# A change to a kernel

A Trainium2 kernel in raw Bass. Each change is traced through the code before it is run; then its result is given, and at the end why.

## The inputs

From the reference program:

~~~python
kernel_name = 'mk_xattn_ffn_d1_seqx_r8_26cd4e'
~~~

The reference program's inputs, by name, type and shape:

~~~text
x: float32 [8, 128, 128]
ctx_1024: float32 [8, 77, 128]
L0_xattn_wq: float32 [128, 128]
L0_xattn_wk: float32 [128, 128]
L0_xattn_wv: float32 [128, 128]
L0_xattn_wproj: float32 [128, 128]
L0_ffn_gate_w: float32 [32, 128]
L0_ffn_gate_bias: float32 [32]
L0_ffn_expert_gate: float32 [32, 64, 128]
L0_ffn_expert_up: float32 [32, 64, 128]
L0_ffn_expert_down: float32 [32, 128, 64]
L0_ffn_shared_gate: float32 [128, 128]
L0_ffn_shared_up: float32 [128, 128]
L0_ffn_shared_down: float32 [128, 128]
~~~

## The kernel

This version passes the check below.

~~~python
from contextlib import ExitStack
import concourse.bass as bass
from concourse import mybir
ALU = mybir.AluOpType
ACT = mybir.ActivationFunctionType
AX = mybir.AxisListType
F32 = mybir.dt.float32
I32 = mybir.dt.int32
BF16 = mybir.dt.bfloat16
F16 = mybir.dt.float16
P = 128
D = 128
B, S, SKV = 8, 128, 77
NH, HD = 16, 8
HALVES = 2
BH = B // HALVES * NH
TOK = B // HALVES * S
KV = B // HALVES * SKV
RR = S // NH
RL = TOK // P
C = D // HD
NKEY = SKV * C
CH = 4
CB = 2
CHUNKS = BH // (CH * CB)
NT = HALVES * CHUNKS
BUF = 3
NE = 32
NG = 4
TOPK = 8
PAIRS = NE // 2
UNITS = PAIRS + 1
ROUTED_SCALING = 2.5
EPS = 1e-5
XSCALE = 4096.0
WSCALE = 16384.0
SCALE = float(HD) ** -0.5
LN4096 = 8.317766166719343
PARTS = 3
ROWS = PARTS * PARTS * HD
VC = 3 * HD + 1
def block_kernel(nc, x, ctxT, wattn, gwT, gbias, eg, eu, ed, cf32, cbf16, cf16, csel, out):
    kd = nc.dram_tensor("kd", (HALVES, PARTS, HD, C, KV), BF16).ap()
    vd = nc.dram_tensor("vd", (B, HD, C, SKV), F32).ap()
    qd = nc.dram_tensor("qd", (HALVES, PARTS, HD, C, TOK), BF16).ap()
    od = nc.dram_tensor("od", (HALVES, C, RR, HD, BH), F32).ap()
    with ExitStack() as ctx:
        def sb(name, shape, dt=F32):
            return ctx.enter_context(nc.sbuf_tensor(name, shape, dt))
        def sem(name):
            return ctx.enter_context(nc.semaphore(name))
        x_sb = sb("x_sb", [P, HALVES, RL, D])
        ctx_sb = sb("ctx_sb", [P, HALVES, KV])
        wat = sb("wat", [P, 4, D])
        gw = sb("gw", [P, NE])
        gb = sb("gb", [P, NE])
        egu = sb("egu", [P, 2, UNITS, P])
        eds = sb("eds", [P, UNITS, P])
        VS = eds[0:B * HD].rearrange("p u m -> p (u m)")[:, 0:NKEY].rearrange("p (c n) -> p c n", c=C)
        cf = sb("cf", [P, P + NG * NG])
        cb = sb("cb", [P, P + CH * SKV], BF16)
        ch = sb("ch", [P, P], F16)
        sel = sb("sel", [3 * NE, PAIRS, P], BF16)
        identf = cf[:, 0:P]
        lower = cf[:, P:P + NG * NG]
        identb = cb[:, 0:P]
        maskneg = cb[:, P:P + CH * SKV]
        wall = sb("wall", [P, 2])
        wpow = sb("wpow", [P, 2])
        wfac = sb("wfac", [P, 2])
        winv = sb("winv", [P, 2])
        wh = sb("wh", [P, 2, UNITS * P], F16)
        wl = sb("wl", [P, 2, UNITS * P], F16)
        wmax = sb("wmax", [P, 2])
        wabs = wl[:, :, :].rearrange("p k n -> p (k n)").bitcast(F32)
        wsc = egu[:, :, :, :].rearrange("p k u m -> p k (u m)")
        stats = sb("stats", [P, HALVES * RL, 6])
        mv = sb("mv", [P, HALVES * RL, 2])
        lnv = sb("lnv", [P, HALVES * RL])
        lni = sb("lni", [P, HALVES * RL], I32)
        lny = sb("lny", [P, HALVES * RL])
        lnt = sb("lnt", [P, HALVES * RL])
        xn = sb("xn", [P, HALVES * RL, D])
        xn2 = xn[:, :, :].rearrange("p (f r) d -> p f r d", f=HALVES)
        y = xn2
        xnT = sb("xnT", [P, HALVES, TOK])
        xn2T = xnT
        xh = sb("xh", [P, HALVES, TOK], F16)
        xl = sb("xl", [P, HALVES, TOK], F16)
        QT = sb("QT", [P, HALVES, PARTS, TOK], BF16)
        KT = sb("KT", [P, HALVES, PARTS, KV], BF16)
        VT = sb("VT", [P, HALVES * KV])
        res = sb("res", [P, HALVES * KV])
        Sm = sb("Sm", [P, BUF, CB, CH, SKV])
        x1 = sb("x1", [P, HALVES, RL, D])
        vres = Sm.rearrange("p b g i j -> p (b g i j)")[:, 0:2 * TOK].rearrange("p (b n) -> p b n", b=2)
        qres = x1[:, 1].rearrange("p l d -> p (l d)")
        QS = sb("QS", [ROWS, HALVES, C * RR, BH], BF16)
        KS = sb("KS", [P, HALVES, C, KV], BF16)
        P32 = KS[:, 0].rearrange("p c n -> p (c n)").bitcast(F32)[:, 0:BUF * CB * CH * SKV]\
            .rearrange("p (b g i j) -> p b g i j", b=BUF, g=CB, i=CH)
        KR = sb("KR", [ROWS, B, NKEY], BF16)
        VR = sb("VR", [B * HD, NKEY])
        VV = sb("VV", [SKV, B * NH, VC], BF16)
        mx = sb("mx", [P, BUF, CB * CH])
        Ph = sb("Ph", [P, BUF, CB, CH, SKV], F16)
        Pl = sb("Pl", [P, BUF, CB, CH, SKV], F16)
        PT = sb("PT", [SKV, 2, 2, CB * CH * P], F16)
        osum = sb("osum", [P, 2, CB * CH, HD])
        oden = sb("oden", [P, 2, CB * CH])
        On = QT[:, :].rearrange("p f a n -> p (f a n)").bitcast(F32)[:, 0:HALVES * HD * BH]\
            .rearrange("p (f e n) -> p f e n", f=HALVES, e=HD)
        CT = sb("CT", [P, HALVES, RR, BH])
        bias12 = sb("bias12", [P, 1])
        wres = sb("wres", [P, RL, NE])
        gs = sb("gs", [P, RL, NE])
        ge = wres
        gsc = sb("gsc", [P, RL, NE])
        th = sb("th", [P, 6, RL * NG * 4])
        grp = sb("grp", [P, RL, NG])
        cmp = sb("cmp", [P, 2, RL, NG, NG])
        gcnt = sb("gcnt", [P, RL, NG])
        msk = sb("msk", [P, RL, NE])
        top8 = sb("top8", [P, RL, 8])
        repl = sb("repl", [P, RL, NE])
        wgt = sb("wgt", [P, RL, NE])
        wsum = sb("wsum", [P, RL])
        w3 = sb("w3", [P, RL, 3, NE], BF16)
        W3T = sb("W3T", [3 * NE, HALVES, TOK], BF16)
        flat = egu[:, :, :, :].rearrange("p k u m -> p (k u m)")
        sg, h1, hw = (flat[:, 2 * TOK * i:2 * TOK * (i + 1)].rearrange("p (b n) -> p b n", b=2) for i in range(3))
        ps = ctx.enter_context(nc.psum_tensor("ps", [P, 8, 512], F32))
        MISC = 7
        s_cf = sem("s_cf")
        s_x = [sem(f"s_x{i}") for i in range(HALVES)]
        s_ctx = sem("s_ctx")
        s_gw = sem("s_gw")
        s_eg = sem("s_eg")
        s_eu = sem("s_eu")
        k_high = sem("k_high")
        k_rest = sem("k_rest")
        k_middle = sem("k_middle")
        s_ed = sem("s_ed")
        s_cb = sem("s_cb")
        consts_set = sem("consts_set")
        k1_ordered = sem("k1_ordered")
        dve = sem("dve")
        wmax_ready = sem("wmax_ready")
        wall_ready = sem("wall_ready")
        wfac_ready = sem("wfac_ready")
        whigh_ready = sem("whigh_ready")
        wlow_ready = sem("wlow_ready")
        xn_ready = sem("xn_ready")
        xnT_psum = sem("xnT_psum")
        xnT_ready = sem("xnT_ready")
        k_psum = sem("k_psum")
        v_psum = sem("v_psum")
        q_psum = sem("q_psum")
        k_split = sem("k_split")
        v_copied = sem("v_copied")
        q_split = sem("q_split")
        k_dram = [sem(f"k_dram{i}") for i in range(HALVES)]
        v_dram = sem("v_dram")
        q_dram = sem("q_dram")
        o_dram = sem("o_dram")
        k_spread = [sem(f"k_spread{i}") for i in range(HALVES)]
        v_spread = sem("v_spread")
        q_spread = [sem(f"q_spread{i}") for i in range(HALVES)]
        c_spread = [sem(f"c_spread{i}") for i in range(HALVES)]
        k_ordered = sem("k_ordered")
        v_ordered = sem("v_ordered")
        vT_psum = sem("vT_psum")
        v_split = sem("v_split")
        scores_ready = sem("scores_ready")
        scores_used = sem("scores_used")
        exps_ready = sem("exps_ready")
        low_ready = sem("low_ready")
        pT_psum = sem("pT_psum")
        pT_high = sem("pT_high")
        pT_low = sem("pT_low")
        pv_ready = sem("pv_ready")
        o_ready = sem("o_ready")
        proj_psum = sem("proj_psum")
        xn2_ready = sem("xn2_ready")
        xn2T_psum = sem("xn2T_psum")
        xn2T_ready = sem("xn2T_ready")
        xlow_ready = sem("xlow_ready")
        logits_psum = sem("logits_psum")
        gscore_ready = sem("gscore_ready")
        w3_ready = sem("w3_ready")
        w3T_psum = sem("w3T_psum")
        w3T_ready = sem("w3T_ready")
        g_psum = sem("g_psum")
        u_psum = sem("u_psum")
        wb_psum = sem("wb_psum")
        silu_ready = sem("silu_ready")
        h_ready = sem("h_ready")
        down_done = sem("down_done")
        y_ready = sem("y_ready")
        s_out = sem("s_out")
        def token_view(t, hf, rh):
            v = t.rearrange("(f n) s d -> f (n s) d", f=HALVES)[hf]
            return v.rearrange("(a h l) d -> h a l d", h=2, l=RL)[rh]
        WN, W_EARLY, WLOW0 = 8, 2, 6
        LOW_ACT = 6
        PER_OP, PER_OP1 = 6, 5
        POST = {0: dict(proj=10, turn=12, logits=13),
                1: dict(proj=2, turn=7, logits=9, w3=15)}
        block = ctx.enter_context(nc.Block())
        @block.sync
        def _(sp):
            def load_rows(hf):
                for rh in range(2):
                    sp.dma_start(x_sb[64 * rh:64 * rh + 64, hf], token_view(x, hf, rh)).then_inc(s_x[hf], 16)
            load_rows(0)
            sp.dma_start(ctx_sb[:, :, :], ctxT).then_inc(s_ctx, 16)
            sp.dma_start(wat[:, :, :], wattn).then_inc(s_ctx, 16)
            sp.dma_start(cf[:, :], cf32).then_inc(s_cf, 16)
            load_rows(1)
            sp.dma_start(egu[:, 0], eg).then_inc(s_eg, 16)
            sp.dma_start(egu[:, 1], eu).then_inc(s_eu, 16)
            sp.dma_start(cb[:, :], cbf16).then_inc(s_cb, 16)
            sp.dma_start(ch[:, :], cf16).then_inc(s_cb, 16)
            sp.wait_ge(k_split, 1)
            for hf in range(HALVES):
                sp.dma_start(kd[hf].rearrange("a e c n -> (e c) a n"), KT[:, hf]).then_inc(k_dram[hf], 16)
            sp.wait_ge(v_copied, 1)
            sp.dma_start(vd.rearrange("b e c n -> (e c) b n"), VT[:, :]).then_inc(v_dram, 16)
            def spread_keys(hf):
                sp.wait_ge(k_dram[hf], 16)
                for i in range(PARTS):
                    sp.dma_start(KS[PARTS * HD * i:PARTS * HD * (i + 1), hf].rearrange("p c n -> p (c n)"),
                                 kd[hf].rearrange("a e c n -> e a (c n)")).then_inc(k_spread[hf], 16)
            def store_queries(hf):
                sp.wait_ge(q_split, hf + 1)
                sp.dma_start(qd[hf].rearrange("a e c n -> (e c) a n"), QT[:, hf]).then_inc(q_dram, 16)
            def spread_queries(hf):
                sp.wait_ge(q_dram, 16 * (hf + 1))
                sp.dma_start(QS[:, hf].rearrange("p c n -> p (c n)"),
                             qd[hf].rearrange("a e c n -> (a e) (c n)").unsqueeze(1)
                             .broadcast_to([PARTS * HD, PARTS, C * TOK])).then_inc(q_spread[hf], 16)
            spread_keys(0)
            store_queries(0)
            sp.wait_ge(v_dram, 16)
            sp.dma_start(VS, vd.rearrange("b e c n -> (b e) c n")).then_inc(v_spread, 16)
            spread_keys(1)
            spread_queries(0)
            store_queries(1)
            spread_queries(1)
            sp.dma_start(gw[:, :], gwT).then_inc(s_gw, 16)
            sp.dma_start(gb[:, :], gbias.partition_broadcast(P)).then_inc(s_gw, 16)
            sp.dma_start(sel[:, :, :], csel).then_inc(s_gw, 16)
            sp.wait_ge(v_ordered, 1)
            sp.dma_start(eds[:, :, :], ed).then_inc(s_ed, 16)
            for hf in range(HALVES):
                sp.wait_ge(o_ready, CHUNKS * (hf + 1))
                sp.dma_start(od[hf].rearrange("c r e n -> (c r) e n"), On[:, hf]).then_inc(o_dram, 16)
                sp.wait_ge(o_dram, 16 * (hf + 1))
                sp.dma_start(CT[:, hf], od[hf].rearrange("c r e n -> e c r n")).then_inc(c_spread[hf], 16)
            for hf in range(HALVES):
                sp.wait_ge(y_ready, hf + 1)
                for rh in range(2):
                    sp.dma_start(token_view(out, hf, rh), y[64 * rh:64 * rh + 64, hf]).then_inc(s_out, 16)
            sp.wait_ge(s_out, 16 * 2 * HALVES)
        def evacuate_low(t, engine, copy):
            engine.wait_ge(pT_psum, t + 1)
            if t >= 2:
                engine.wait_ge(pv_ready, t - 1)
            copy(PT[:, t % 2, 1, :].bitcast(F32), ps[0:SKV, 5, :]).then_inc(pT_low, 1)
        @block.gpsimd
        def _(pool):
            nc.gpsimd.memset(bias12[:, :], LN4096).then_inc(consts_set, 1)
            pool.wait_ge(consts_set, 1)
            nc.gpsimd.memset(VV[:, :, VC - 1:VC], 1.0).then_inc(consts_set, 1)
            pool.wait_ge(wmax_ready, 2)
            nc.gpsimd.partition_all_reduce(wall[:, :], wmax[:, :], P, bass.bass_isa.ReduceOp.max).then_inc(wall_ready, 1)
            pool.wait_ge(wall_ready, 1)
            pool.wait_ge(k_spread[1], 16 * PARTS)
            for t in range(NT):
                pool.wait_ge(exps_ready, t + 1)
                if t:
                    pool.wait_ge(low_ready, t)
                if t >= BUF:
                    pool.wait_ge(pT_psum, t - BUF + 1)
                nc.gpsimd.tensor_tensor(Pl[:, t % BUF], P32[:, t % BUF], Ph[:, t % BUF], ALU.subtract)\
                    .then_inc(low_ready, 1)
                if t < 6:
                    b, a = 4 + t // 3, 26 * (t % 3)
                    e = min(a + 26, SKV)
                    pool.wait_ge(low_ready, t + 1)
                    nc.gpsimd.tensor_copy(KR[:, b, C * a:C * e].rearrange("p (r c) -> p r c", c=C),
                                          KS[0:ROWS, 1, :, SKV * (b - 4) + a:SKV * (b - 4) + e].rearrange("p c r -> p r c"))\
                        .then_inc(k1_ordered, 1)
                    pool.wait_ge(k1_ordered, t + 1)
                if WLOW0 <= t < WLOW0 + WN:
                    f = t - WLOW0
                    a, b = f * UNITS * P // WN, (f + 1) * UNITS * P // WN
                    pool.wait_ge(whigh_ready, f + 1)
                    pool.wait_ge(low_ready, t + 1)
                    nc.gpsimd.tensor_tensor(wl[:, :, a:b], wsc[:, :, a:b], wh[:, :, a:b], ALU.subtract)\
                        .then_inc(wlow_ready, 1)
                    pool.wait_ge(wlow_ready, f + 1)
        @block.scalar
        def _(act):
            def key_order(batches):
                for b in batches:
                    n = SKV * (b % 4)
                    i = nc.scalar.copy(KR[:, b].rearrange("p (r c) -> p r c", c=C),
                                       KS[0:ROWS, b // 4, :, n:n + SKV].rearrange("p c r -> p r c"))
                i.then_inc(k_ordered, 1)
            def exps(t):
                act.wait_ge(scores_used, t + 1)
                if t >= BUF:
                    act.wait_ge(pT_psum, t - BUF + 1)
                    act.wait_ge(low_ready, t - BUF + 1)
                b = t % BUF
                nc.scalar.activation(Ph[:, b], Sm[:, b], ACT.Exp, bias=bias12[:, 0:1], scale=SCALE)
                nc.scalar.activation(P32[:, b], Sm[:, b], ACT.Exp, bias=bias12[:, 0:1], scale=SCALE)\
                    .then_inc(exps_ready, 1)
            def weights_high(f):
                a, b = f * UNITS * P // WN, (f + 1) * UNITS * P // WN
                for k in range(2):
                    nc.scalar.activation(wh[:, k, a:b], wsc[:, k, a:b], ACT.Copy, scale=wfac[:, k:k + 1])
                    i = nc.scalar.activation(wsc[:, k, a:b], wsc[:, k, a:b], ACT.Copy, scale=wfac[:, k:k + 1])
                i.then_inc(whigh_ready, 1)
            def post(hf, at):
                step = POST[hf]
                if at == step["turn"]:
                    act.wait_ge(xn2T_psum, hf + 1)
                    nc.scalar.copy(xn2T[:, hf], ps[:, MISC, :])
                    nc.scalar.mul(xh[:, hf], ps[:, MISC, :], XSCALE).then_inc(xn2T_ready, 1)
                if at == step["logits"]:
                    act.wait_ge(logits_psum, hf + 1)
                    if hf:
                        act.wait_ge(w3_ready, hf)
                    logits = ps[:, MISC, 0:RL * NE].rearrange("p (r e) -> p r e", e=NE)
                    if hf:
                        nc.scalar.activation(gs[:, :, :], logits, ACT.Sigmoid).then_inc(gscore_ready, 1)
                    else:
                        nc.scalar.activation(ge[:, :, :], logits, ACT.Exp, scale=-1.0).then_inc(gscore_ready, 1)
                if at == step.get("w3", NT):
                    act.wait_ge(w3T_psum, hf + 1)
                    nc.scalar.copy(W3T[:, hf], ps[0:3 * NE, MISC, 0:TOK // 2].bitcast(BF16)).then_inc(w3T_ready, 1)
            act.wait_ge(k_psum, 1)
            nc.scalar.copy(KT[:, :, 0], ps[:, 2:4, 0:KV]).then_inc(k_high, 1)
            act.wait_ge(k_rest, 1)
            nc.scalar.copy(KT[:, :, 1], res[:, :].rearrange("p (f n) -> p f n", f=HALVES)).then_inc(k_middle, 1)
            def magnitudes(k, loaded):
                act.wait_ge(loaded, 16)
                if k:
                    act.wait_ge(wmax_ready, 1)
                nc.scalar.activation(wabs, wsc[:, k], ACT.Abs, accum_out=wmax[:, k:k + 1]).then_inc(wmax_ready, 1)
            def rows_turned(hf):
                act.wait_ge(xnT_psum, hf + 1)
                nc.scalar.copy(xnT[:, hf], ps[:, 3 * hf, :]).then_inc(xnT_ready, 1)
            rows_turned(0)
            act.wait_ge(v_psum, 1)
            nc.scalar.copy(VT[:, :].rearrange("p (f n) -> p f n", f=HALVES), ps[:, 4:6, 0:KV]).then_inc(v_copied, 1)
            magnitudes(0, s_eg)
            magnitudes(1, s_eu)
            act.wait_ge(v_spread, 16)
            nc.scalar.copy(VR[:, :].rearrange("p (r c) -> p r c", c=C), VS.rearrange("p c r -> p r c")).then_inc(v_ordered, 1)
            rows_turned(1)
            act.wait_ge(k_spread[0], 16 * PARTS)
            key_order([2, 3])
            act.wait_ge(wfac_ready, 1)
            for f in range(W_EARLY):
                weights_high(f)
            act.wait_ge(consts_set, 1)
            exps(0)
            for t in range(NT):
                if t + 1 < NT:
                    exps(t + 1)
                act.wait_ge(pT_psum, t + 1)
                if t >= 2:
                    act.wait_ge(pv_ready, t - 1)
                nc.scalar.copy(PT[:, t % 2, 0, :].bitcast(F32), ps[0:SKV, 4, :]).then_inc(pT_high, 1)
                if t >= LOW_ACT:
                    evacuate_low(t, act, nc.scalar.copy)
                if t in (1, 3):
                    act.wait_ge(k_spread[1], 16 * PARTS)
                    key_order([6 + t // 2])
                if W_EARLY + t < WN:
                    weights_high(W_EARLY + t)
                post(0, t)
            for hf in range(HALVES):
                for u in range(UNITS):
                    n = hf * UNITS + u
                    act.wait_ge(g_psum, n + 1)
                    if n >= 2:
                        act.wait_ge(h_ready, n - 1)
                    nc.scalar.activation(sg[:, n % 2], ps[:, n % 2, :], ACT.Silu, scale=winv[:, 0:1]).then_inc(silu_ready, 1)
                    if n == 1:
                        post(0, NT)
                    if hf == 0 and u:
                        post(1, u - 1)
        @block.vector
        def _(v):
            steps = [0]
            def link(ins):
                steps[0] += 1
                ins.then_inc(dve, 1)
                v.wait_ge(dve, steps[0])
            def after(ins):
                steps[0] += 1
                n = steps[0]
                ins.then_inc(dve, 1)
                yield
                v.wait_ge(dve, n)
            def row_stats(tiles):
                n = len(tiles)
                for r in range(n):
                    i = nc.vector.bn_stats(stats[:, r], tiles[r])
                    if r % 2:
                        yield from after(i)
                for r in range(n):
                    i = nc.vector.bn_aggr(mv[:, r], stats[:, r])
                yield from after(i)
                var, guess, y, t = lnv[:, 0:n], lni[:, 0:n], lny[:, 0:n], lnt[:, 0:n]
                yield from after(nc.vector.tensor_scalar(var, mv[:, 0:n, 1], EPS, None, ALU.add))
                yield from after(nc.vector.tensor_scalar(guess, var.bitcast(I32), 1, None, ALU.logical_shift_right))
                yield from after(nc.vector.tensor_scalar(y.bitcast(I32), guess, -1.0, 1597463007.0, ALU.mult, ALU.add))
                for _ in range(3):
                    yield from after(nc.vector.tensor_tensor(t, y, y, ALU.mult))
                    yield from after(nc.vector.scalar_tensor_tensor(out=t, in0=t, scalar=-0.5, in1=var, op0=ALU.mult, op1=ALU.mult))
                    yield from after(nc.vector.scalar_tensor_tensor(out=y, in0=t, scalar=1.5, in1=y, op0=ALU.add, op1=ALU.mult))
            def normalise_row(dst, src, r):
                return nc.vector.tensor_scalar(dst, src, mv[:, r, 0:1], lny[:, r:r + 1], ALU.subtract, ALU.mult)
            def split3(hi, mid, lo, src, tmp, done):
                yield from after(nc.vector.tensor_copy(hi, src))
                yield from after(nc.vector.tensor_tensor(tmp, src, hi, ALU.subtract))
                yield from after(nc.vector.tensor_copy(mid, tmp))
                nc.vector.tensor_tensor(lo, tmp, mid, ALU.subtract).then_inc(done, 1)
                yield
            def keys_split():
                rest = res[:, :].rearrange("p (f n) -> p f n", f=HALVES)
                v.wait_ge(k_high, 1)
                nc.vector.tensor_tensor(rest, ps[:, 2:4, 0:KV], KT[:, :, 0], ALU.subtract).then_inc(k_rest, 1)
                yield
                v.wait_ge(k_middle, 1)
                nc.vector.tensor_tensor(KT[:, :, 2], rest, KT[:, :, 1], ALU.subtract).then_inc(k_split, 1)
                yield
            def values_split(bank):
                src = ps[0:SKV, 4 + bank, :].rearrange("p (h b e) -> p h b e", h=NH // 2, b=B)
                part = [VV[:, :].rearrange("p (b h) k -> p h b k", h=NH)[:, NH // 2 * bank:NH // 2 * (bank + 1), :, HD * k:HD * (k + 1)]
                        for k in range(3)]
                tmp = vres[0:SKV, bank].rearrange("p (h b e) -> p h b e", h=NH // 2, b=B)
                yield from split3(part[0], part[1], part[2], src, tmp, v_split)
            def key_order(batches):
                for b in batches:
                    i = nc.vector.tensor_copy(KR[:, b].rearrange("p (r c) -> p r c", c=C),
                                              KS[0:ROWS, 0, :, SKV * b:SKV * (b + 1)].rearrange("p c r -> p r c"))
                i.then_inc(k_ordered, 1)
            def shift(t):
                v.wait_ge(scores_ready, t + 1)
                if t >= BUF:
                    v.wait_ge(exps_ready, t - BUF + 1)
                sc = ps[:, 2 * (t % 2):2 * (t % 2) + 2, 0:CH * SKV].rearrange("p g (i j) -> p g i j", j=SKV)
                m = mx[:, t % BUF].rearrange("p (g i) -> p g i", g=CB)
                link(nc.vector.tensor_reduce(m, sc, axis=AX.X, op=ALU.max))
                nc.vector.tensor_tensor(Sm[:, t % BUF], sc, m.unsqueeze(3).broadcast_to([P, CB, CH, SKV]),
                                        ALU.subtract).then_inc(scores_used, 1)
            def divide(t):
                hf, k = t // CHUNKS, t % CHUNKS
                v.wait_ge(pv_ready, t + 1)
                if t >= 2:
                    v.wait_ge(o_ready, t - 1)
                n = CB * CH
                o = ps[:, 6, 0:32 * n].rearrange("p (i k) -> p i k", k=32)
                s, d = osum[:, t % 2], oden[:, t % 2]
                nc.vector.reciprocal(d, o[:, :, VC - 1])
                link(nc.vector.tensor_reduce(s, o[:, :, 0:3 * HD].rearrange("p i (a e) -> p i e a", a=3), axis=AX.X, op=ALU.add))
                nc.vector.tensor_tensor(On[:, hf, :, n * k:n * (k + 1)].rearrange("p e i -> p i e"), s,
                                        d.unsqueeze(2).broadcast_to([P, n, HD]), ALU.mult).then_inc(o_ready, 1)
            def weight_factors():
                v.wait_ge(wall_ready, 1)
                link(nc.vector.tensor_scalar(wpow[:, :], wall[:, :], 2.0 ** -60, None, ALU.max))
                link(nc.vector.tensor_scalar(wpow[:, :].bitcast(I32), wpow[:, :].bitcast(I32), 0x7F800000, None,
                                             ALU.bitwise_and))
                nc.vector.tensor_scalar(winv[:, :], wpow[:, :], 1.0 / (WSCALE * XSCALE), None, ALU.mult)
                link(nc.vector.reciprocal(wfac[:, :], wpow[:, :]))
                nc.vector.tensor_scalar(wfac[:, :], wfac[:, :], WSCALE, None, ALU.mult).then_inc(wfac_ready, 1)
            def gate_scores(hf):
                v.wait_ge(gscore_ready, hf + 1)
                if hf == 0:
                    yield from after(nc.vector.tensor_scalar(ge[:, :, :], ge[:, :, :], 1.0, None, ALU.add))
                    yield from after(nc.vector.reciprocal(gs[:, :, :], ge[:, :, :]))
                yield from after(nc.vector.tensor_tensor(gsc[:, :, :], gs[:, :, :], gb[:, :].unsqueeze(1).broadcast_to([P, RL, NE]), ALU.add))
                hi = gsc[:, :, :].rearrange("p r (g k) -> p (r g) k", g=NG)
                lo = None
                n = NE // NG // 2
                k = 0
                while n >= 1:
                    a, b = hi[:, :, 0:n], hi[:, :, n:2 * n]
                    nh = th[:, 2 * (k % 2), 0:RL * NG * n].rearrange("p (q n) -> p q n", n=n)
                    nl = th[:, 2 * (k % 2) + 1, 0:RL * NG * n].rearrange("p (q n) -> p q n", n=n)
                    tl = th[:, 4, 0:RL * NG * n].rearrange("p (q n) -> p q n", n=n)
                    tm = th[:, 5, 0:RL * NG * n].rearrange("p (q n) -> p q n", n=n)
                    nc.vector.tensor_tensor(nh, a, b, ALU.max)
                    if lo is None:
                        yield from after(nc.vector.tensor_tensor(nl, a, b, ALU.min))
                    else:
                        nc.vector.tensor_tensor(tl, a, b, ALU.min)
                        yield from after(nc.vector.tensor_tensor(tm, lo[:, :, 0:n], lo[:, :, n:2 * n], ALU.max))
                        yield from after(nc.vector.tensor_tensor(nl, tl, tm, ALU.max))
                    hi, lo = nh, nl
                    n //= 2
                    k += 1
                g3 = grp[:, :, :]
                yield from after(nc.vector.tensor_tensor(g3, hi.rearrange("p (r g) n -> p r (g n)", r=RL),
                                             lo.rearrange("p (r g) n -> p r (g n)", r=RL), ALU.add))
            def gate_weights(hf):
                g3 = grp[:, :, :]
                other = g3.unsqueeze(2).broadcast_to([P, RL, NG, NG])
                own = g3.unsqueeze(3).broadcast_to([P, RL, NG, NG])
                nc.vector.tensor_tensor(cmp[:, 0], other, own, ALU.is_gt)
                yield from after(nc.vector.tensor_tensor(cmp[:, 1], other, own, ALU.is_equal))
                low4 = lower.rearrange("p (i j) -> p i j", i=NG).unsqueeze(1).broadcast_to([P, RL, NG, NG])
                yield from after(nc.vector.tensor_tensor(cmp[:, 1], cmp[:, 1], low4, ALU.mult))
                yield from after(nc.vector.tensor_reduce(gcnt[:, :, :].rearrange("p r g -> p (r g)"),
                                                         cmp[:, :].rearrange("p k r i j -> p (r i) k j"),
                                                         axis=AX.XY, op=ALU.add))
                yield from after(nc.vector.scalar_tensor_tensor(
                    out=msk[:, :, :].rearrange("p r (g k) -> p (r g) k", g=NG),
                    in0=gcnt[:, :, :].rearrange("p r g -> p (r g)").unsqueeze(2).broadcast_to([P, RL * NG, NE // NG]),
                    scalar=1.5, in1=gsc[:, :, :].rearrange("p r (g k) -> p (r g) k", g=NG), op0=ALU.is_lt, op1=ALU.mult))
                for r in range(RL):
                    i = nc.vector.max(top8[:, r], msk[:, r])
                yield from after(i)
                for r in range(RL):
                    i = nc.vector.match_replace(out=repl[:, r], in_to_replace=top8[:, r], in_values=msk[:, r], imm_value=-3.0e38)
                yield from after(i)
                yield from after(nc.vector.tensor_tensor(repl[:, :, :], repl[:, :, :], msk[:, :, :], ALU.not_equal))
                yield from after(nc.vector.tensor_tensor(wgt[:, :, :], gs[:, :, :], repl[:, :, :], ALU.mult))
                yield from after(nc.vector.tensor_reduce(wsum[:, :], wgt[:, :, :], axis=AX.X, op=ALU.add))
                yield from after(nc.vector.tensor_scalar(wsum[:, :], wsum[:, :], 1e-20, 1.0 / ROUTED_SCALING, ALU.add, ALU.mult))
                yield from after(nc.vector.reciprocal(wsum[:, :], wsum[:, :]))
                if hf:
                    v.wait_ge(w3T_psum, hf)
                factor = wsum[:, :].unsqueeze(2).broadcast_to([P, RL, NE])
                nc.vector.tensor_tensor(w3[:, :, 0], wgt[:, :, :], factor, ALU.mult)
                yield from after(nc.vector.tensor_tensor(wgt[:, :, :], wgt[:, :, :], factor, ALU.mult))
                yield from after(nc.vector.tensor_tensor(wres[:, :, :], wgt[:, :, :], w3[:, :, 0], ALU.subtract))
                yield from after(nc.vector.tensor_copy(w3[:, :, 1], wres[:, :, :]))
                nc.vector.tensor_tensor(w3[:, :, 2], wres[:, :, :], w3[:, :, 1], ALU.subtract).then_inc(w3_ready, 1)
            now = [0]
            def from_step(hf, name):
                while now[0] < POST[hf][name] + hf:
                    yield
            def post(hf):
                yield from from_step(hf, "proj")
                v.wait_ge(proj_psum, hf + 1)
                yield from after(nc.vector.tensor_tensor(x1[:, hf].rearrange("p l d -> p (l d)"),
                                                         x_sb[:, hf].rearrange("p l d -> p (l d)"), ps[:, MISC, :], ALU.add))
                yield from row_stats([x1[:, hf, r] for r in range(RL)])
                for r in range(RL):
                    i = normalise_row(xn2[:, hf, r], x1[:, hf, r], r)
                    if r < RL - 1:
                        yield
                i.then_inc(xn2_ready, 1)
                yield
                v.wait_ge(xn2_ready, hf + 1)
                yield from from_step(hf, "turn")
                v.wait_ge(xn2T_ready, hf + 1)
                nc.vector.scalar_tensor_tensor(out=xl[:, hf], in0=ps[:, MISC, :], scalar=XSCALE, in1=xh[:, hf],
                                               op0=ALU.mult, op1=ALU.subtract).then_inc(xlow_ready, 1)
                yield
                yield from from_step(hf, "logits")
                yield from gate_scores(hf)
                yield from gate_weights(hf)
            def all_of(stage):
                for _ in stage:
                    pass
            def some_of(stage, n):
                for _ in range(n):
                    next(stage, None)
            def beside(stage, other):
                for _ in stage:
                    next(other, None)
            def together(*stages):
                while stages:
                    stages = [s for s in stages if next(s, NT) != NT]
            def rows_norm(hf):
                v.wait_ge(s_x[hf], 32)
                if hf:
                    v.wait_ge(xn_ready, hf)
                yield from row_stats([x_sb[:, hf, r] for r in range(RL)])
                for r in range(RL):
                    i = normalise_row(xn[:, RL * hf + r], x_sb[:, hf, r], r)
                i.then_inc(xn_ready, 1)
                yield
            def queries_split(hf):
                v.wait_ge(q_psum, hf + 1)
                yield from split3(QT[:, hf, 0], QT[:, hf, 1], QT[:, hf, 2], ps[:, 6 + hf, :], qres[:, :], q_split)
            all_of(rows_norm(0))
            norm = rows_norm(1)
            beside(keys_split(), norm)
            beside(queries_split(0), norm)
            all_of(norm)
            weight_factors()
            v.wait_ge(k_spread[0], 16 * PARTS)
            key_order([0, 1])
            v.wait_ge(vT_psum, 1)
            together(values_split(0), values_split(1))
            v.wait_ge(v_split, 2)
            shift(0)
            shift(1)
            all_of(queries_split(1))
            stage = post(0)
            for t in range(NT):
                n = PER_OP if t > POST[0]["proj"] else 0
                if t >= 2:
                    if t == 2:
                        v.wait_ge(q_dram, 32)
                    divide(t - 2)
                    some_of(stage, n)
                if t + 2 < NT:
                    shift(t + 2)
                    some_of(stage, n)
                if t < LOW_ACT:
                    evacuate_low(t, v, nc.vector.tensor_copy)
                now[0] = t
                some_of(stage, n)
            divide(NT - 2)
            some_of(stage, PER_OP)
            divide(NT - 1)
            now[0] = NT
            for hf in range(HALVES):
                for u in range(UNITS):
                    m = hf * UNITS + u
                    n = PER_OP1 if hf == 0 and u > POST[1]["proj"] else 0
                    if m == 1:
                        all_of(stage)
                        stage, now[0] = post(1), 0
                    v.wait_ge(silu_ready, m + 1)
                    v.wait_ge(u_psum, m + 1)
                    if m >= 2:
                        v.wait_ge(down_done, m - 1)
                    up_dst = h1 if u else hw
                    i = nc.vector.scalar_tensor_tensor(out=up_dst[:, m % 2], in0=ps[:, 2 + m % 2, :], scalar=winv[:, 1:2],
                                                       in1=sg[:, m % 2], op0=ALU.mult, op1=ALU.mult)
                    if u:
                        part = after(i)
                        next(part)
                        some_of(stage, min(n, 1))
                        next(part, None)
                        v.wait_ge(wb_psum, hf * PAIRS + u)
                        i = nc.vector.tensor_tensor(hw[:, m % 2], h1[:, m % 2], ps[:, 4 + m % 2, :], ALU.mult)
                    i.then_inc(h_ready, 1)
                    now[0] = u
                    some_of(stage, n)
                if hf == 0:
                    now[0] = NT
                    all_of(stage)
                v.wait_ge(down_done, UNITS * (hf + 1))
                nc.vector.tensor_tensor(y[:, hf].rearrange("p l d -> p (l d)"),
                                        x1[:, hf].rearrange("p l d -> p (l d)"), ps[:, 6, :], ALU.add).then_inc(y_ready, 1)
        @block.tensor
        def _(pe):
            mm = nc.tensor.matmul
            pe.wait_ge(s_ctx, 32)
            for hf in range(HALVES):
                i = mm(ps[:, 2 + hf, 0:KV], wat[:, 1], ctx_sb[:, hf], start=True, stop=True)
            i.then_inc(k_psum, 1)
            pe.wait_ge(s_cf, 16)
            def queries(hf):
                pe.wait_ge(xn_ready, hf + 1)
                if hf:
                    pe.wait_ge(k_split, 1)
                for r in range(RL):
                    i = nc.tensor.transpose(ps[:, 3 * hf, P * r:P * (r + 1)], xn[:, RL * hf + r], identf)
                i.then_inc(xnT_psum, 1)
                if hf == 0:
                    for f in range(HALVES):
                        i = mm(ps[:, 4 + f, 0:KV], wat[:, 2], ctx_sb[:, f], start=True, stop=True)
                    i.then_inc(v_psum, 1)
                pe.wait_ge(xnT_ready, hf + 1)
                mm(ps[:, 6 + hf, :], wat[:, 0], xnT[:, hf], start=True, stop=True).then_inc(q_psum, 1)
            def values():
                pe.wait_ge(v_ordered, 1)
                for h in range(NH):
                    i = nc.tensor.transpose(ps[0:SKV, 4 + h // 8, 64 * (h % 8):64 * (h % 8) + 64],
                                            VR[:, SKV * h:SKV * (h + 1)], identf[0:B * HD, 0:B * HD])
                i.then_inc(vT_psum, 1)
            def scores(t):
                hf, k = t // CHUNKS, t % CHUNKS
                if t >= 2:
                    pe.wait_ge(scores_used, t - 1)
                if k == 0:
                    pe.wait_ge(q_spread[hf], 16)
                    pe.wait_ge(k_ordered, 2 + 2 * hf)
                    if hf:
                        pe.wait_ge(k1_ordered, 6)
                for g in range(CB):
                    bank = 2 * (t % 2) + g
                    mm(ps[:, bank, 0:CH * SKV], identb, maskneg, start=True, stop=False)
                    for i in range(CH):
                        n = CH * (CB * k + g) + i
                        h = n % NH
                        last = mm(ps[:, bank, SKV * i:SKV * (i + 1)], QS[:, hf, :, n],
                                  KR[:, hf * (B // HALVES) + n // NH, SKV * h:SKV * (h + 1)], start=False, stop=(i == CH - 1))
                last.then_inc(scores_ready, 1)
            def turn(t):
                pe.wait_ge(low_ready, t + 1)
                if t == 0:
                    pe.wait_ge(v_split, 2)
                if t >= 1:
                    pe.wait_ge(pT_high, t)
                    pe.wait_ge(pT_low, t)
                for part, src in ((0, Ph), (1, Pl)):
                    for q in range(CB * CH):
                        last = nc.tensor.transpose(ps[0:SKV, 4 + part, 64 * q:64 * (q + 1)].bitcast(F16),
                                                   src[:, t % BUF, q // CH, q % CH, :], ch[:, :])
                last.then_inc(pT_psum, 1)
            def weigh(t):
                hf, k = t // CHUNKS, t % CHUNKS
                pe.wait_ge(pT_high, t + 1)
                pe.wait_ge(pT_low, t + 1)
                if t >= 1:
                    pe.wait_ge(o_ready, t)
                else:
                    pe.wait_ge(q_split, 1)
                for q in range(CB * CH):
                    for part in range(2):
                        last = mm(ps[:, 6, 32 * q:32 * q + VC], PT[:, t % 2, part, P * q:P * (q + 1)],
                                  VV[:, CB * CH * t + q, :], start=(part == 0), stop=(part == 1))
                last.then_inc(pv_ready, 1)
            def post(hf, at):
                step = POST[hf]
                if at == step["proj"]:
                    pe.wait_ge(c_spread[hf], 16)
                    for r in range(RL):
                        last = mm(ps[:, MISC, P * r:P * (r + 1)],
                                  CT[:, hf, 2 * r:2 * r + 2, :].rearrange("p r n -> p (r n)"), wat[:, 3],
                                  start=True, stop=True)
                    last.then_inc(proj_psum, 1)
                if at == step["turn"]:
                    pe.wait_ge(xn2_ready, hf + 1)
                    for r in range(RL):
                        last = nc.tensor.transpose(ps[:, MISC, P * r:P * (r + 1)], xn2[:, hf, r], identf)
                    last.then_inc(xn2T_psum, 1)
                if at == step["logits"]:
                    pe.wait_ge(s_gw, 48)
                    pe.wait_ge(xlow_ready, hf + 1)
                    for r in range(RL):
                        last = mm(ps[:, MISC, NE * r:NE * (r + 1)], xn2T[:, hf, P * r:P * (r + 1)], gw[:, :],
                                  start=True, stop=True)
                    last.then_inc(logits_psum, 1)
                if at == step.get("w3", NT):
                    pe.wait_ge(w3_ready, hf + 1)
                    for r in range(RL):
                        last = nc.tensor.transpose(ps[0:3 * NE, MISC, 64 * r:64 * (r + 1)].bitcast(BF16),
                                                   w3[:, r].rearrange("p a e -> p (a e)"), identb)
                    last.then_inc(w3T_psum, 1)
            queries(0)
            values()
            queries(1)
            pe.wait_ge(s_cb, 32)
            for t in range(2):
                scores(t)
            for t in range(NT):
                if t + 2 < NT:
                    scores(t + 2)
                turn(t)
                if t >= 1:
                    weigh(t - 1)
                post(0, t)
            pe.wait_ge(wlow_ready, WN)
            pe.wait_ge(scores_used, NT)
            def up(n):
                hf, u = n // UNITS, (n % UNITS - 1) % UNITS
                if u == PAIRS:
                    pe.wait_ge(xlow_ready, hf + 1)
                for k, ready in ((0, g_psum), (1, u_psum)):
                    if n >= 2:
                        pe.wait_ge(h_ready if k else silu_ready, n - 1)
                    w, wlo = wh[:, k, P * u:P * (u + 1)], wl[:, k, P * u:P * (u + 1)]
                    o = ps[:, 2 * k + n % 2, :]
                    mm(o, w, xh[:, hf], start=True, stop=False)
                    mm(o, w, xl[:, hf], start=False, stop=False)
                    mm(o, wlo, xh[:, hf], start=False, stop=True).then_inc(ready, 1)
            def routing(n):
                hf, u = n // UNITS, n % UNITS - 1
                if u == 0:
                    pe.wait_ge(w3T_ready, hf + 1)
                if n == 1:
                    pe.wait_ge(pT_high, NT)
                    pe.wait_ge(pT_low, NT)
                if u >= 0:
                    mm(ps[:, 4 + n % 2, :], sel[:, u], W3T[:, hf], start=True, stop=True).then_inc(wb_psum, 1)
            def down(n):
                hf, at = n // UNITS, n % UNITS
                u = (at - 1) % UNITS
                pe.wait_ge(h_ready, n + 1)
                if at == 0:
                    if hf:
                        pe.wait_ge(y_ready, hf)
                    else:
                        pe.wait_ge(o_ready, NT)
                for r in range(RL):
                    last = mm(ps[:, 6, P * r:P * (r + 1)], hw[:, n % 2, P * r:P * (r + 1)], eds[:, u],
                              start=(at == 0 and r == 0), stop=(at == UNITS - 1 and r == RL - 1))
                last.then_inc(down_done, 1)
                if hf == 0:
                    post(1, at)
            up(0)
            weigh(NT - 1)
            pe.wait_ge(s_ed, 16)
            for n in range(HALVES * UNITS):
                if n + 1 < HALVES * UNITS:
                    up(n + 1)
                    if n == 0:
                        post(0, NT)
                    routing(n + 1)
                down(n)
def kernel(x, ctx_1024, L0_xattn_wq, L0_xattn_wk, L0_xattn_wv, L0_xattn_wproj, L0_ffn_gate_w, L0_ffn_gate_bias,
           L0_ffn_expert_gate, L0_ffn_expert_up, L0_ffn_expert_down, L0_ffn_shared_gate, L0_ffn_shared_up,
           L0_ffn_shared_down):
    import numpy as np
    import ml_dtypes
    import concourse.bacc as bacc
    from concourse.bass_utils import run_bass_kernel_spmd
    def a(t):
        return np.ascontiguousarray(t)
    x = a(x)
    ctxT = a(np.asarray(ctx_1024).reshape(B * SKV, D).T).reshape(D, HALVES, KV)
    def lane_first(t):
        return t.reshape(D, C, HD).transpose(0, 2, 1).reshape(D, D)
    wattn = [lane_first(np.asarray(w).T) for w in (L0_xattn_wq, L0_xattn_wk, L0_xattn_wv)]
    wattn = a(np.stack(wattn + [lane_first(np.asarray(L0_xattn_wproj)).T], 1))
    gwT = a(np.asarray(L0_ffn_gate_w).T)
    def rows(e, s):
        t = np.concatenate([np.asarray(e).reshape(-1, D), np.asarray(s)], 0)
        return a(t.T.reshape(D, UNITS, P))
    eg = rows(L0_ffn_expert_gate, L0_ffn_shared_gate)
    eu = rows(L0_ffn_expert_up, L0_ffn_shared_up)
    dn = np.concatenate([np.asarray(L0_ffn_expert_down).transpose(0, 2, 1).reshape(-1, D),
                         np.asarray(L0_ffn_shared_down).T], 0)
    ed = a(dn.reshape(UNITS, P, D).transpose(1, 0, 2))
    p = np.arange(P)
    r = p % RR
    query = C * (RL * (r % 2) + r // 2) + p // RR
    neg = np.where(np.arange(SKV)[None, :] > query[:, None], -1e30, 0.0)
    cbf16 = np.concatenate([np.eye(P)] + [neg] * CH, 1).astype(ml_dtypes.bfloat16)
    low = np.tril(np.ones((NG, NG)), -1).reshape(1, -1).repeat(P, 0)
    cf32 = np.concatenate([np.eye(P), low], 1).astype(np.float32)
    cf16 = np.eye(P).astype(np.float16)
    expert = 2 * np.arange(PAIRS)[:, None] + np.arange(P)[None, :] // 64
    csel = np.tile(np.arange(NE)[:, None, None] == expert[None], (3, 1, 1)).astype(ml_dtypes.bfloat16)
    arrays = {"x": x, "ctxT": ctxT, "wattn": wattn, "gwT": gwT, "gbias": a(L0_ffn_gate_bias), "eg": eg, "eu": eu,
              "ed": ed, "cf32": cf32, "cbf16": cbf16, "cf16": cf16, "csel": csel}
    nc = bacc.Bacc("TRN2", target_bir_lowering=False, num_devices=1)
    aps = [nc.dram_tensor(k, t.shape, mybir.dt.from_np(t.dtype), kind="ExternalInput").ap() for k, t in arrays.items()]
    out = nc.dram_tensor("out", (B, S, D), F32, kind="ExternalOutput").ap()
    block_kernel(nc, *aps, out)
    r = run_bass_kernel_spmd(nc, [arrays], core_ids=[0])
    return r.results[0]["out"]
~~~

## The check

Each version is built for the chip and then run in the instruction-level simulator with its race detector on. The run must end, and the outputs must be finite and agree with the reference within bounds. A version can fail by a data race, a semaphore race, a deadlock, NaN or inf, wrong values, a read of memory that it has not written, or a refusal by the build. The simulator fills memory that was never written with NaN and refuses most reads of bytes that still belong to an earlier tile.

## Change 1, to the kernel above

~~~diff
--- before.py
+++ after.py
@@ -93,7 +93,8 @@
         res = sb("res", [P, HALVES * KV])
         Sm = sb("Sm", [P, BUF, CB, CH, SKV])
         x1 = sb("x1", [P, HALVES, RL, D])
-        vres = Sm.rearrange("p b g i j -> p (b g i j)")[:, 0:2 * TOK].rearrange("p (b n) -> p b n", b=2)
+        CT = sb("CT", [P, HALVES, RR, BH])
+        vres = CT.rearrange("p f r n -> p f (r n)")
         qres = x1[:, 1].rearrange("p l d -> p (l d)")
         QS = sb("QS", [ROWS, HALVES, C * RR, BH], BF16)
         KS = sb("KS", [P, HALVES, C, KV], BF16)
@@ -110,7 +111,6 @@
         oden = sb("oden", [P, 2, CB * CH])
         On = QT[:, :].rearrange("p f a n -> p (f a n)").bitcast(F32)[:, 0:HALVES * HD * BH]\
             .rearrange("p (f e n) -> p f e n", f=HALVES, e=HD)
-        CT = sb("CT", [P, HALVES, RR, BH])
         bias12 = sb("bias12", [P, 1])
         wres = sb("wres", [P, RL, NE])
         gs = sb("gs", [P, RL, NE])
@@ -171,6 +171,8 @@
         v_ordered = sem("v_ordered")
         vT_psum = sem("vT_psum")
         v_split = sem("v_split")
+        v_rest = sem("v_rest")
+        v_middle = sem("v_middle")
         scores_ready = sem("scores_ready")
         scores_used = sem("scores_used")
         exps_ready = sem("exps_ready")
@@ -201,9 +203,8 @@
         def token_view(t, hf, rh):
             v = t.rearrange("(f n) s d -> f (n s) d", f=HALVES)[hf]
             return v.rearrange("(a h l) d -> h a l d", h=2, l=RL)[rh]
-        WN, W_EARLY, WLOW0 = 8, 2, 6
-        LOW_ACT = 6
-        PER_OP, PER_OP1 = 6, 5
+        WN, W_EARLY, W0, WLOW0, LOW_ACT, KEYS_ACT = 8, 1, 2, 6, 6, (0, 1)
+        PER_OP, PER_OP_END, PER_OP1 = 6, 3, 4
         POST = {0: dict(proj=10, turn=12, logits=13),
                 1: dict(proj=2, turn=7, logits=9, w3=15)}
         block = ctx.enter_context(nc.Block())
@@ -262,6 +263,10 @@
                 for rh in range(2):
                     sp.dma_start(token_view(out, hf, rh), y[64 * rh:64 * rh + 64, hf]).then_inc(s_out, 16)
             sp.wait_ge(s_out, 16 * 2 * HALVES)
+        def value_part(bank, k):
+            return VV[:, :].rearrange("p (b h) k -> p h b k", h=NH)[:, NH // 2 * bank:NH // 2 * (bank + 1), :, HD * k:HD * (k + 1)]
+        def value_rest(bank):
+            return vres[0:SKV, bank].rearrange("p (h b e) -> p h b e", h=NH // 2, b=B)
         def evacuate_low(t, engine, copy):
             engine.wait_ge(pT_psum, t + 1)
             if t >= 2:
@@ -275,6 +280,13 @@
             pool.wait_ge(wmax_ready, 2)
             nc.gpsimd.partition_all_reduce(wall[:, :], wmax[:, :], P, bass.bass_isa.ReduceOp.max).then_inc(wall_ready, 1)
             pool.wait_ge(wall_ready, 1)
+            for bank in range(2):
+                pool.wait_ge(v_rest, bank + 1)
+                nc.gpsimd.tensor_copy(value_part(bank, 1), value_rest(bank)).then_inc(v_middle, 1)
+                pool.wait_ge(v_middle, bank + 1)
+                nc.gpsimd.tensor_tensor(value_part(bank, 2), value_rest(bank), value_part(bank, 1), ALU.subtract)\
+                    .then_inc(v_split, 1)
+                pool.wait_ge(v_split, bank + 1)
             pool.wait_ge(k_spread[1], 16 * PARTS)
             for t in range(NT):
                 pool.wait_ge(exps_ready, t + 1)
@@ -377,11 +389,11 @@
                 nc.scalar.copy(PT[:, t % 2, 0, :].bitcast(F32), ps[0:SKV, 4, :]).then_inc(pT_high, 1)
                 if t >= LOW_ACT:
                     evacuate_low(t, act, nc.scalar.copy)
-                if t in (1, 3):
+                if t in KEYS_ACT:
                     act.wait_ge(k_spread[1], 16 * PARTS)
-                    key_order([6 + t // 2])
-                if W_EARLY + t < WN:
-                    weights_high(W_EARLY + t)
+                    key_order([6 + KEYS_ACT.index(t)])
+                if 0 <= t - W0 < WN - W_EARLY:
+                    weights_high(W_EARLY + t - W0)
                 post(0, t)
             for hf in range(HALVES):
                 for u in range(UNITS):
@@ -440,12 +452,12 @@
                 v.wait_ge(k_middle, 1)
                 nc.vector.tensor_tensor(KT[:, :, 2], rest, KT[:, :, 1], ALU.subtract).then_inc(k_split, 1)
                 yield
-            def values_split(bank):
+            def values_high(bank):
+                v.wait_ge(vT_psum, 1)
                 src = ps[0:SKV, 4 + bank, :].rearrange("p (h b e) -> p h b e", h=NH // 2, b=B)
-                part = [VV[:, :].rearrange("p (b h) k -> p h b k", h=NH)[:, NH // 2 * bank:NH // 2 * (bank + 1), :, HD * k:HD * (k + 1)]
-                        for k in range(3)]
-                tmp = vres[0:SKV, bank].rearrange("p (h b e) -> p h b e", h=NH // 2, b=B)
-                yield from split3(part[0], part[1], part[2], src, tmp, v_split)
+                yield from after(nc.vector.tensor_copy(value_part(bank, 0), src))
+                nc.vector.tensor_tensor(value_rest(bank), src, value_part(bank, 0), ALU.subtract).then_inc(v_rest, 1)
+                yield
             def key_order(batches):
                 for b in batches:
                     i = nc.vector.tensor_copy(KR[:, b].rearrange("p (r c) -> p r c", c=C),
@@ -600,15 +612,13 @@
             weight_factors()
             v.wait_ge(k_spread[0], 16 * PARTS)
             key_order([0, 1])
-            v.wait_ge(vT_psum, 1)
-            together(values_split(0), values_split(1))
-            v.wait_ge(v_split, 2)
+            together(values_high(0), values_high(1))
             shift(0)
             shift(1)
             all_of(queries_split(1))
             stage = post(0)
             for t in range(NT):
-                n = PER_OP if t > POST[0]["proj"] else 0
+                n = 0 if t <= POST[0]["proj"] else PER_OP if t < POST[0]["logits"] + 1 else PER_OP_END
                 if t >= 2:
                     if t == 2:
                         v.wait_ge(q_dram, 32)
@@ -622,7 +632,7 @@
                 now[0] = t
                 some_of(stage, n)
             divide(NT - 2)
-            some_of(stage, PER_OP)
+            some_of(stage, PER_OP_END)
             divide(NT - 1)
             now[0] = NT
             for hf in range(HALVES):
@@ -703,7 +713,7 @@
             def turn(t):
                 pe.wait_ge(low_ready, t + 1)
                 if t == 0:
-                    pe.wait_ge(v_split, 2)
+                    pe.wait_ge(v_rest, 2)
                 if t >= 1:
                     pe.wait_ge(pT_high, t)
                     pe.wait_ge(pT_low, t)
@@ -716,6 +726,8 @@
                 hf, k = t // CHUNKS, t % CHUNKS
                 pe.wait_ge(pT_high, t + 1)
                 pe.wait_ge(pT_low, t + 1)
+                if t == 0:
+                    pe.wait_ge(v_split, 2)
                 if t >= 1:
                     pe.wait_ge(o_ready, t)
                 else:
~~~

### Trace

1. Hunks in order.
 - CT is allocated earlier, and `vres` becomes a view of CT instead of Sm.
 - Semaphores `v_rest` and `v_middle` are added.
 - Constants: W_EARLY 2→1, W0=2 and KEYS_ACT=(0,1) are new, PER_OP_END=3 is new, PER_OP1 5→4.
 - `value_part` and `value_rest` views are added.
 - Pool gains a copy and a subtract per bank, ahead of its `k_spread[1]` wait.
 - ScalarE moves batches 6 and 7 to t=0,1 and shifts `weights_high`.
 - VectorE's `values_split` becomes `values_high`; its `v_split` and shared `vT_psum` waits go.
 - The step counts per tile change.
 - PE's turn(0) waits on `v_rest`, and weigh(0) on `v_split`.

2. Shape and space of `vres`. CT is [128, 2, 8, 64], so "p f (r n)" gives [128, 2, 512]. `value_rest(bank)` splits 512 as 8·8·8 (h, b, e), matching `value_part`: 8 heads, 8 batches, 8 columns. No tensor is added, so total space is unchanged.

3. Does CT get its projection data while the residue is still in use? The later writer is `sp.dma_start(CT[:, hf], ...)`, behind `o_dram`, behind `o_ready` ≥ 8. Each `o_ready` comes from divide, which waits `pv_ready`. weigh(0) now waits `v_split` ≥ 2, the second pool subtract. That subtract follows both residue writes and all pool reads. The chain covers both CT halves, and the suspicion closes on `pe.wait_ge(v_split, 2)`.

4. VectorE by hand. `together(values_high(0), values_high(1))`: round one waits `vT_psum` ≥ 1 and issues copy0 (dve=k), then copy1 (dve=k+1). Round two waits dve≥k and issues sub0 with `v_rest`→1, then waits dve≥k+1 and issues sub1 with `v_rest`→2. Each subtract reads its high part only after that part's completion wait. The Trainium skill's vector page warns that a same-engine read after write needs a semaphore; these have one. Both increments come from one in-order engine.

5. Pool by hand. bank 0: `v_rest`≥1, copy to part 1 (`v_middle`=1), wait 1, subtract to part 2 (`v_split`=1), wait 1. bank 1 repeats with 2. Writers and readers use SBUF only; the Trainium skill says GpSimd cannot touch PSUM, and neither operand is PSUM. Operands start at partition 0, with three free dims at most. float32 with a 16-bit operand already occurs in the Pl subtract. The waits between pool instructions also satisfy the cross-core warning. Do part 0 writes for bank 1 clash with pool writes? Columns 0:8 against 8:24 of 25 are disjoint bytes, and column 24 belongs to the memset.

6. VV before use. weigh reads all 25 columns. Part 0 is complete behind `v_rest`, parts 1 and 2 behind `v_split`. Column 24 comes from the earlier pool memset; later pool instructions signal `low_ready`, which turn(0) waits for. That chain is untouched.

7. PSUM banks 4 and 5. turn(0) overwrites them with `v_rest` ≥ 2. The last VectorE reads of both banks are sub0 and sub1, which carry those increments. The copies finished before them through dve. No read remains open, so the weaker semaphore suffices for the banks.

8. What did the removed VectorE `v_split` wait protect? shift(0) writes Sm, which was `vres`. Sm no longer has that alias, so shift(0) may run while pool reads CT. `qres` is x1[:,1], separate. Closed by the new `vres` line.

9. Cycle at startup? Pool waits `v_rest`. VectorE reaches it after `wall_ready` (issued before by pool), `k_spread[0]`, and `vT_psum`, which needs ScalarE's `v_ordered`, behind `v_spread`. None needs pool's later work. turn(0) waits `low_ready` 1, after `v_split` 2, which needs nothing from turn(0). No cycle.

10. `k_ordered`. scores(0) waits 2: one from VectorE [0,1], one from ScalarE [2,3]. Could batch 6's earlier increment meet it? It is issued at t=0 after `pT_psum` ≥ 1, from turn(0), after scores(0) on PE. Not possible. scores(8) waits 4, satisfied by t=0 and t=1. `KEYS_ACT.index(t)` gives batches 6 and 7. Both read KS half 1 after `k_spread[1]`; P32 occupies 7392 of the 9856 bytes of half 0.

11. weights_high. f=0 is early; t=2 gives f=1, t=5 gives f=4, t=8 gives f=7: eight slices. Pool needs `whigh_ready` f+1 at its t=6+f: 1 at t=6, 8 at t=13. ScalarE issues slice 7 at t=8, and exps(9) there needs only `low_ready` 7. No cycle and no missed slice.

12. PER_OP counts. For t=11..13 n stays 6. The stage takes 18 steps at t=11; step 20, in the first group of t=12, issues `xn2_ready`. The last group of t=12 issues `xlow_ready`. Only t≥14 is slower (3). Does PE need anything from those steps? post(0, NT) waits `w3_ready` 1 after up(1), and VectorE runs `all_of(stage)` at m=1, after waiting only for silu_ready 1 and u_psum 1 at m=0. ScalarE's logits step is at t=13, already passed. Closed.

13. PER_OP1=4, giving 5 steps per unit including the middle one. proj becomes eligible when now=3: u=3 gives 4, u=4 9, u=5 14, u=6 19, and the middle step of u=7 is 20, issuing `xn2_ready` 2. PE's post(1,7) follows down(7), which needs h_ready 8, emitted just after. This is later than before but not blocked. At now=8 VectorE waits `xn2T_ready` 2: ScalarE's post(1,7) runs at u=8 and PE's turn in down(7). `xlow_ready` 2 is out at u=8, before PE's logits at down(9).

14. Gate part for half 1. gate_scores yields 1+1+2+2+1=7, gate_weights 14; call 22 issues `w3_ready` 2. Starting at now=10: u=10 gives 4, 11→9, 12→14, 13→19, and u=14 reaches 22 in its last group. PE waits at down(15). Even at u=16 VectorE needs only up(16), issued before down(15). No deadlock; `w3T_psum` 1 was met long before.

15. Weighing. The riskiest new access is pool's read of the residue in CT and its write of VV, beside PE and the later CT DMA. It is closed by `pe.wait_ge(v_split, 2)` in weigh(0), with `v_rest` covering the banks. Numerically the three parts are the same quantities. No fault follows from any step, so a pass is forecast.

Verdict before the run: it passes the check (chance of passing: 93 in 100).

### Result

The version passed the check.

## Why change 1 passed

A near version deadlocked:

~~~text
DeadlockException: Deadlock detected!
simulate(): machine quiescent with 5 timeline(s) still parked — deadlock:
  Core 0: PE waits for ACT, ACT waits for PE.
  Core 0: PE is stuck at I-1655 (EventSemaphore, just before kernel.py:706): k_ordered (Sem141) is 2 and must be >= 4. ACT I-370 (TensorCopy, kernel.py:320) would add 1, but comes 22 instructions after I-338, where ACT is stuck; 1 more instruction would add to it.
  Core 0: ACT is stuck at I-338 (EventSemaphore, just before kernel.py:389): pT_psum (Sem151) is 6 and must be >= 7. PE I-1684 (Matmult, kernel.py:722) would add 1, but comes 27 instructions after I-1655, where PE is stuck; 9 more instructions would add to it.
[cut]
~~~

From that version to this one:

~~~diff
--- before.py
+++ after.py
@@ -204,5 +204,5 @@
             v = t.rearrange("(f n) s d -> f (n s) d", f=HALVES)[hf]
             return v.rearrange("(a h l) d -> h a l d", h=2, l=RL)[rh]
-        WN, W_EARLY, W0, WLOW0, LOW_ACT, KEYS_ACT = 8, 1, 0, 6, 6, (8, 9)
+        WN, W_EARLY, W0, WLOW0, LOW_ACT, KEYS_ACT = 8, 1, 2, 6, 6, (0, 1)
         PER_OP, PER_OP_END, PER_OP1 = 6, 3, 4
         POST = {0: dict(proj=10, turn=12, logits=13),
~~~

The easiest place to break was the point at which ScalarE orders batches 6 and 7. `scores(8)` has hf=1 and k=0, so it waits for `k_ordered` ≥ 4. PE issues it in trip 6, ahead of `turn(6)`, and `turn(6)` gives `pT_psum` its seventh increment. ScalarE's trip 6 waits for `pT_psum` ≥ 7 before its PT copy. Both batches must therefore be ordered by trip 5. `KEYS_ACT` = `(0, 1)` does so: two early increments, then one each at t=0 and t=1, make 4.

The near version had `(8, 9)`. Its message shows this cycle: PE is at `k_ordered` 2 of 4, ACT is at `pT_psum` 6 of 7, ACT's I-370 comes 22 instructions after I-338, and PE's I-1684 comes 27 after I-1655. The rule comes from the code and the message: an in-order stream cannot pass a wait whose increment lies behind the other engine's wait, if that wait's increment in turn lies behind the first wait. `W0` differed too, but neither stuck wait is on `whigh_ready`. No run of W0=0 with `(0, 1)` is shown.

The moved residue holds as well. `Sm` is no longer aliased, and `pe.wait_ge(v_split, 2)` in `weigh(0)` keeps the later CT DMA behind Pool's reads. `pe.wait_ge(v_rest, 2)` protects banks 4 and 5.

On a chip. No chip run of this version is shown, and a pass in the simulator leaves that open.

The trace in hindsight. The forecast was right. Step 10 touched the deciding place: it found `k_ordered` 4 reached at t=0 and t=1. It did not set that against PE's wait in trip 6 before `turn(6)`, so the margin (trip 5 at the latest) is missing. Step 15 ranked the CT residue as riskiest; its closing lines are right.

Step 11, "needs only `low_ready` 7", is false: `exps(9)` also waits for `scores_used` ≥ 10 and `pT_psum` ≥ 7. Step 14, "needs only up(16)", is false: at u=16 VectorE also waits for `wb_psum` ≥ 16, from `routing(16)`, and `down_done` ≥ 15, from `down(14)`. Both are issued before `down(15)`, so the conclusion stands.

The result settles for the simulator that steps 12 to 14 hide no deadlock.

To carry over. When work that signals a semaphore moves to another trip of an engine's loop, find the trip in which the consumer waits for it, and check that the producer can reach its new trip without anything the consumer issues after that wait.
